# A change to a kernel

A Trainium2 kernel in raw Bass. Each change is traced through the code before it is run; then its result is given, and at the end why.

## The inputs

From the reference program:

~~~python
kernel_name = 'mk_dlrm_tower_d1_rec_r8_5de726'
~~~

The reference program's inputs, by name, type and shape:

~~~text
dense_ctx: float32 [1024, 16]
ids: int32 [1024, 32]
tbl_0: float32 [125000, 64]
tbl_1: float32 [125000, 64]
tbl_2: float32 [12500, 64]
tbl_3: float32 [1250, 64]
tbl_4: float32 [1000, 64]
tbl_5: float32 [1000, 64]
tbl_6: float32 [12500, 64]
tbl_7: float32 [1000, 64]
tbl_8: float32 [1250, 64]
tbl_9: float32 [1250, 64]
tbl_10: float32 [125000, 64]
tbl_11: float32 [12500, 64]
tbl_12: float32 [1250, 64]
tbl_13: float32 [1000, 64]
tbl_14: float32 [12500, 64]
tbl_15: float32 [1250, 64]
tbl_16: float32 [1250, 64]
tbl_17: float32 [1250, 64]
tbl_18: float32 [1000, 64]
tbl_19: float32 [1250, 64]
tbl_20: float32 [1250, 64]
tbl_21: float32 [1250, 64]
tbl_22: float32 [1250, 64]
tbl_23: float32 [1000, 64]
tbl_24: float32 [1000, 64]
tbl_25: float32 [1000, 64]
tbl_26: float32 [1250, 64]
tbl_27: float32 [12500, 64]
tbl_28: float32 [12500, 64]
tbl_29: float32 [1250, 64]
tbl_30: float32 [12500, 64]
tbl_31: float32 [1250, 64]
W_top1: float32 [512, 512]
b_top1: float32 [512]
W_top2: float32 [512, 256]
b_top2: float32 [256]
W_top3: float32 [256, 1]
L0_rec_kernel: float32 [64, 496, 64]
~~~

## The kernel

This version passes the check below. Lines that stand in the diff are not repeated here, as marked.

~~~python
from contextlib import ExitStack
import numpy as np
import concourse.bass as bass
from concourse import mybir
F32 = mybir.dt.float32
F32R = mybir.dt.float32r
I32 = mybir.dt.int32
ALU = mybir.AluOpType
ACT = mybir.ActivationFunctionType
P = 128
BATCH, FIELDS, EMBED, DENSE = 1024, 32, 64, 16
HIDDEN1, HIDDEN2 = 512, 256
HALVES = 2
HB = BATCH // HALVES
# ... lines 15 to 65 stand in the diff
        def sb(name, shape, dt=F32):
            return ctx.enter_context(nc.sbuf_tensor(name, shape, dt))
        def pb(name, shape):
            return ctx.enter_context(nc.psum_tensor(name, shape, F32))
        def sem(name):
            return ctx.enter_context(nc.semaphore(name))
        ids_sb = sb("ids_sb", [P, TILES, FIELDS], I32)
        ident_sb = sb("ident_sb", [P, P])
        sel_sb = sb("sel_sb", [P, GROUP_QUADS, 32])
        b1_sb = sb("b1_sb", [P, MT1])
        b2_sb = sb("b2_sb", [P, MT2])
        w1_sb = sb("w1_sb", [P, GROUPS, HIDDEN1])
        w2_sb = sb("w2_sb", [P, MT1, HIDDEN2])
        w3_sb = sb("w3_sb", [P, MT2])
        gathered = sb("gathered", [P, G_RING, SUBS, P])
# ... lines 81 to 96 stand in the diff
        couple_gathered = [sem(f"couple_gathered{i}") for i in range(G_RING)]
# ... lines 98 to 163 stand in the diff
        def _(pool):
            def gather_couple(n):
                h, m = divmod(n, COUPLES)
                if n >= G_RING:
                    pool.wait_ge(couple_transposed, n - G_RING + 1)
                for s in range(2):
                    for t in range(SUBS):
                        f = 2 * m + s
                        pool.indirect_dma_start(
# ... lines 173 to 378 stand in the diff
            selector[s * EMBED:(s + 1) * EMBED, n, 2 * n + s] = 1.0
    dense = get["dense_ctx"].reshape(P, TILES, DENSE).transpose(2, 1, 0).reshape(DENSE, BATCH)
    arrays = {
        "ids": get["ids"],
        "dense_rows": dense,
        "k_blocks": k_blocks.reshape(EMBED, -1),
        "w1": get["W_top1"][order.ravel()],
        "b1": get["b_top1"].reshape(MT1, P).T,
        "w2": get["W_top2"],
        "b2": get["b_top2"].reshape(MT2, P).T,
        "w3": get["W_top3"].reshape(MT2, P).T,
        "ident": np.eye(P, dtype=np.float32),
        "selector": selector.reshape(P, -1),
    }
    arrays |= {f"tbl_{f}": get[f"tbl_{f}"] for f in range(FIELDS)}
    arrays = {f"in_{name}": np.ascontiguousarray(a) for name, a in arrays.items()}
    nc = bacc.Bacc("TRN2", target_bir_lowering=False, num_devices=1)
    aps = {name[3:]: nc.dram_tensor(name, a.shape, mybir.dt.from_np(a.dtype), kind="ExternalInput").ap()
           for name, a in arrays.items()}
    y = nc.dram_tensor("out_y", (BATCH, 1), F32, kind="ExternalOutput").ap()
    tables = [aps.pop(f"tbl_{f}") for f in range(FIELDS)]
    interaction_tower(nc, tables=tables, y=y, **aps)
    r = run_bass_kernel_spmd(nc, [arrays], core_ids=[0])
    return r.results[0]["out_y"]
~~~

## The check

Each version is built for the chip and then run in the instruction-level simulator with its race detector on. The run must end, and the outputs must be finite and agree with the reference within bounds. A version can fail by a data race, a semaphore race, a deadlock, NaN or inf, wrong values, a read of memory that it has not written, or a refusal by the build. The simulator fills memory that was never written with NaN and refuses most reads of bytes that still belong to an earlier tile.

## Change 1, to the kernel above

~~~diff
--- before.py
+++ after.py
@@ -15,51 +15,79 @@
 SUBS = HB // P
 TILES = BATCH // P
 COUPLES = FIELDS // 2
-BLOCKS = [(j, m) for j in range(1, FIELDS) for m in range((j + 1) // 2)]
+MIXED = 2
+def block_list():
+    blocks = []
+    for m in range(COUPLES):
+        even, odd = 2 * m, 2 * m + 1
+        whole = m - m % 2
+        for j in (even, odd):
+            blocks += [(j, 2 * c, 2 * c + 1, c, m) for c in range(whole)]
+            if m % 2 and j == even:
+                blocks.append((j, 2 * m - 2, 2 * m - 1, m - 1, m))
+        if m % 2:
+            blocks.append((odd, even, odd - 2, COUPLES, m))
+            blocks.append((even - 2, odd, odd - 2, COUPLES + 1, m))
+    return blocks
+BLOCKS = block_list()
 NBLK = len(BLOCKS)
 QUAD = 4
 QUADS = NBLK // QUAD
-DUOS = NBLK // 2
+NPASS = HALVES * QUADS
 GROUP_QUADS = P // (2 * QUAD)
-GROUPS = QUADS // GROUP_QUADS
+GROUPS = -(-QUADS // GROUP_QUADS)
+MT1, MT2 = HIDDEN1 // P, HIDDEN2 // P
+K_RING, S_RING, E_RING, G_RING, Y_RING, B_RING = 3, 6, 4, 7, 4, 3
+LOAD_AHEAD, HI_AHEAD, LO_AHEAD = 7, 3, 2
 CHUNK_QUADS = 4
-CHUNKS = QUADS // CHUNK_QUADS
-MT1, MT2 = HIDDEN1 // P, HIDDEN2 // P
-K_RING, S_RING, E_RING, G_RING, Y_RING, B_RING = 3, 6, 3, 8, 4, 3
-HI_AHEAD, LO_AHEAD = 3, 2
+LOADS = [(h * QUADS + first, min(CHUNK_QUADS, QUADS - first)) for h in range(HALVES)
+         for first in range(0, QUADS, CHUNK_QUADS)]
+LOAD_OF = [(n, x - first) for n, (first, count) in enumerate(LOADS) for x in range(first, first + count)]
+NEEDED = [next((b for b, block in enumerate(BLOCKS) if block[4] == m), 0) for m in range(COUPLES)]
+NEEDED_TO = [max(b for b, block in enumerate(BLOCKS) if block[0] // 2 == m) + 1 for m in range(COUPLES)]
+NCOUPLE = HALVES * COUPLES
+DIRECT = 6
+COUPLE_AHEAD, AHEAD_B = 3, {0: 9, 1: 6, 2: 5, 3: 3, 4: 4, 5: 4, 6: 4, 7: 4}
+def mixed_done(n):
+    h, m = divmod(n, COUPLES)
+    return h * NBLK + NEEDED[m - 1] if m > 1 else 0
+def couple_pass(n):
+    h, m = divmod(n, COUPLES)
+    ahead = 0 if n < DIRECT else AHEAD_B.get(m, COUPLE_AHEAD) if h else COUPLE_AHEAD
+    at = [h * QUADS + NEEDED[m] // QUAD - ahead, couple_pass(n - 1) if n else 0]
+    if n >= E_RING:
+        ph, pm = divmod(n - E_RING, COUPLES)
+        at.append((ph * NBLK + NEEDED_TO[pm] - 1) // QUAD)
+    if m % 2 and mixed_done(n):
+        at.append((mixed_done(n) - 1) // QUAD)
+    return max(at)
+COUPLES_AT = [[n for n in range(NCOUPLE) if couple_pass(n) == x] for x in range(NPASS)]
+def moved_count(n):
+    return sum(k >= DIRECT for k in range(n % E_RING, n + 1, E_RING))
+A1, A2, A3, A4, AE = 16, 70, 84, 96, 3
+GATHER_FROM, GATHER_EVERY, LATE = 20, 3.75, 2.5
+def lo_by_pool(x):
+    return x >= A4 or (A1 <= x < A2 or A3 <= x) and x % AE == 0
+def lo_count(x, pool):
+    return sum(lo_by_pool(k) == pool for k in range(x + 1))
+def gather_pass(n):
+    pace = int(GATHER_FROM + GATHER_EVERY * (n - 11)) if n >= 11 else 0
+    if pace > A2:
+        pace = int(A2 + (pace - A2) * LATE / GATHER_EVERY)
+    return max(pace, couple_pass(n - G_RING) + 1 if n >= G_RING else 0)
+GATHERS_AT = [[n for n in range(NCOUPLE) if gather_pass(n) == x] for x in range(NPASS)]
+def prepared_at(x, ahead):
+    return range(0 if x == 0 else x + ahead, min(x + ahead + 1, NPASS))
+FILLED = [(h * QUADS + min(GROUP_QUADS * (g + 1), QUADS) - 1, h, g) for h in range(HALVES) for g in range(GROUPS)]
 def pair_index(i, j):
     return i * (2 * FIELDS - i - 1) // 2 + j - i - 1
-def z_row(q, s):
-    g, r = divmod(q, GROUP_QUADS * QUAD)
+def z_row(b, s):
+    g, r = divmod(b, GROUP_QUADS * QUAD)
     return g, 32 * (r % QUAD) + 2 * (r // QUAD) + s
-LONE = [q for q, (j, m) in enumerate(BLOCKS) if 2 * m + 1 == j]
-FIRST_BLOCK = [next(q for q, (j, _) in enumerate(BLOCKS) if j // 2 == m) for m in range(COUPLES)]
-END_BLOCK = FIRST_BLOCK[1:] + [NBLK]
-def couple_quad(h, m):
-    need = h * QUADS + FIRST_BLOCK[m] // QUAD
-    ahead = 0 if h == 0 and m < 6 else 2
-    return max(need - ahead, 0)
-COUPLES_AT = [[] for _ in range(HALVES * QUADS)]
-for _h in range(HALVES):
-    for _m in range(COUPLES):
-        COUPLES_AT[couple_quad(_h, _m)].append((_h, _m))
-def lo_by_pool(q):
-    h, n = divmod(q, QUADS)
-    return n >= 40 and n % 3 == 0 if h == 0 else n % 2 == 0 or n >= 36
-def lo_count(q, pool):
-    return sum(lo_by_pool(n) == pool for n in range(q + 1))
-def gather_quad(n):
-    k = n - COUPLES
-    return 0 if k < 0 else 40 + 3 * k if k < 8 else 64 + 4 * (k - 8)
-GATHERS_AT = [[n for n in range(HALVES * COUPLES) if gather_quad(n) == q] for q in range(HALVES * QUADS)]
-HEAD_AT = {QUADS + 3 + n: ("l1", n) for n in range(MT1)}
-HEAD_AT |= {QUADS + 3 + MT1 + 2 + n: ("l2", n) for n in range(MT2)}
-HEAD_AT[QUADS + 3 + MT1 + 2 + MT2 + 2] = ("l3", 0)
-HEAD_STEPS = MT1 + MT2 + 1
-def couples_before(q):
-    return sum(len(couples) for couples in COUPLES_AT[:q + 1])
-def head_pieces_before(q):
-    return sum(at < q for at in HEAD_AT)
+FREE_ROWS = [(GROUPS - 1, 32 * c + 2 * (QUADS % GROUP_QUADS), 32 - 2 * (QUADS % GROUP_QUADS)) for c in range(QUAD)]
+PIECES = [("l1", n) for n in range(MT1)] + [("l2", n) for n in range(MT2)] + [("l3", 0)]
+HEAD_QUADS = [2, 3, 4, 5, 7, 8, 10]
+HEAD_AT = {QUADS + at: i for i, at in enumerate(HEAD_QUADS)}
 def interaction_tower(nc, ids, tables, dense_rows, k_blocks, w1, b1, w2, b2, w3, ident, selector, y):
     ctx = ExitStack()
     with ctx:
@@ -81,16 +109,19 @@
         k_raw = sb("k_raw", [P, K_RING, CHUNK_QUADS, QUAD * P])
         k_hi = sb("k_hi", [P, S_RING, QUAD * P], F32R)
         k_lo = sb("k_lo", [P, S_RING, QUAD * P], F32R)
-        emb = sb("emb", [P, HALVES, COUPLES, HB])
+        emb = sb("emb", [P, HALVES, COUPLES + MIXED, HB])
         split = sb("split", [P, E_RING, 2, HB], F32R)
-        prod = sb("prod", [P, Y_RING, 2 * HB])
+        couple_hi = sb("couple_hi", [P, 2, HB], F32R)
+        couple_lo = sb("couple_lo", [P, 2, HB], F32R)
+        prod = sb("prod", [P, Y_RING, 2, HB])
         z_sb = sb("z_sb", [P, GROUPS, HB])
         h1_sb = sb("h1_sb", [P, MT1, HB])
         h2_sb = sb("h2_sb", [P, MT2, HB])
         y_sb = sb("y_sb", [P, TILES])
-        bil = [pb(f"bil{i}", [P, 2 * HB]) for i in range(B_RING)]
+        bil = [pb(f"bil{i}", [P, 2, HB]) for i in range(B_RING)]
         z_ps = pb("z_ps", [P, HB])
         side_ps = pb("side_ps", [P, HB])
+        bil_banks = [bil[i // 2][:, i % 2, :] for i in range(2 * B_RING)]
         ids_loaded = sem("ids_loaded")
         consts_loaded = sem("consts_loaded")
         head_loaded = sem("head_loaded")
@@ -98,66 +129,72 @@
         k_loaded = [sem(f"k_loaded{i}") for i in range(K_RING)]
         couple_transposed = sem("couple_transposed")
         emb_kept = sem("emb_kept")
+        emb_hi = sem("emb_hi")
+        mixed_kept = sem("mixed_kept")
         emb_lo = sem("emb_lo")
+        emb_moved = [sem(f"emb_moved{i}") for i in range(E_RING)]
         k_hi_ready = sem("k_hi_ready")
         k_lo_by_dve = sem("k_lo_by_dve")
         k_lo_by_pool = sem("k_lo_by_pool")
         block_done = sem("block_done")
         duo_multiplied = sem("duo_multiplied")
-        quad_reduced = sem("quad_reduced")
+        pass_reduced = sem("pass_reduced")
         z_copied = sem("z_copied")
-        dense_placed = [sem(f"dense_placed{g}") for g in range(GROUPS)]
+        dense_placed = sem("dense_placed")
         head_done = sem("head_done")
         head_kept = sem("head_kept")
         y_stored = sem("y_stored")
-        def rows_placed(h, g):
-            return 16 * (h + 1) * sum(z_row(q, 1)[0] == g for q in LONE)
-        def wait_lo(engine, q):
-            if lo_by_pool(q):
-                engine.wait_ge(k_lo_by_pool, lo_count(q, True))
-            else:
-                engine.wait_ge(k_lo_by_dve, lo_count(q, False))
         block = ctx.enter_context(nc.Block())
         @block.sync
         def _(sp):
             sp.dma_start(ids_sb[:, :, :], ids.rearrange("(p t) f -> p t f", p=P)).then_inc(ids_loaded, 16)
-            def load_chunk(n):
+            def load_weights(n):
                 if n >= K_RING:
-                    last = (n - K_RING + 1) * CHUNK_QUADS - 1
+                    last = sum(LOADS[n - K_RING]) - 1
                     sp.wait_ge(k_hi_ready, last + 1)
                     sp.wait_ge(k_lo_by_dve, lo_count(last, False))
                     if lo_count(last, True):
                         sp.wait_ge(k_lo_by_pool, lo_count(last, True))
-                c = n % CHUNKS
-                src = k_blocks[:, c * CHUNK_QUADS * QUAD * P:(c + 1) * CHUNK_QUADS * QUAD * P]
+                first, count = LOADS[n]
+                width = QUAD * P
+                src = k_blocks[:, first % QUADS * width:(first % QUADS + count) * width]
                 for d in range(2):
-                    dst = k_raw[d * EMBED:(d + 1) * EMBED, n % K_RING, :, :].rearrange("p q n -> p (q n)")
+                    dst = k_raw[d * EMBED:(d + 1) * EMBED, n % K_RING, 0:count, :].rearrange("p q n -> p (q n)")
                     sp.dma_start(dst, src).then_inc(k_loaded[n % K_RING], 16)
-            def place_dense(group):
-                h, g = divmod(group, GROUPS)
-                sp.wait_ge(z_copied, group + 1)
-                for f, q in enumerate(LONE):
-                    zg, row = z_row(q, 1)
-                    if zg == g:
-                        sp.dma_start(z_sb[row:row + 1, g, :], dense_rows[f:f + 1, h * HB:(h + 1) * HB])\
-                          .then_inc(dense_placed[g], 16)
-            load_chunk(0)
+            def move_lo(n):
+                sp.wait_ge(emb_lo, n + 1)
+                sp.dma_start(split[EMBED:P, n % E_RING, 0, :].bitcast(F32), couple_lo[0:EMBED, n % 2, :].bitcast(F32))\
+                  .then_inc(emb_moved[n % E_RING], 16)
+                sp.dma_start(split[0:EMBED, n % E_RING, 1, :].bitcast(F32), couple_lo[EMBED:P, n % 2, :].bitcast(F32))\
+                  .then_inc(emb_moved[n % E_RING], 16)
+            def place_dense(h):
+                sp.wait_ge(z_copied, (h + 1) * GROUPS)
+                f = 0
+                for g, row, rows in FREE_ROWS:
+                    sp.dma_start(z_sb[row:row + rows, g, :], dense_rows[f:f + rows, h * HB:(h + 1) * HB])\
+                      .then_inc(dense_placed, 16)
+                    f += rows
+            load_weights(0)
             sp.dma_start(ident_sb[:, :], ident).then_inc(consts_loaded, 16)
             sp.dma_start(sel_sb[:, :, :], selector.rearrange("p (k c) -> p k c", c=32)).then_inc(consts_loaded, 16)
-            load_chunk(1)
-            load_chunk(2)
+            load_weights(1)
+            load_weights(2)
             sp.dma_start(w1_sb[:, :, :], w1.rearrange("(g p) n -> p g n", p=P)).then_inc(head_loaded, 16)
             sp.dma_start(w2_sb[:, :, :], w2.rearrange("(g p) n -> p g n", p=P)).then_inc(head_loaded, 16)
             sp.dma_start(w3_sb[:, :], w3).then_inc(head_loaded, 16)
             sp.dma_start(b1_sb[:, :], b1).then_inc(head_loaded, 16)
             sp.dma_start(b2_sb[:, :], b2).then_inc(head_loaded, 16)
-            for n in range(K_RING, HALVES * CHUNKS):
-                group, left = divmod(n - 3, GROUP_QUADS // CHUNK_QUADS)
-                if left == 0 and group >= 1:
-                    place_dense(group - 1)
-                load_chunk(n)
-            place_dense(HALVES * GROUPS - 1)
-            sp.wait_ge(head_kept, HALVES * HEAD_STEPS)
+            for x in range(NPASS):
+                for n in COUPLES_AT[x]:
+                    if n >= DIRECT:
+                        move_lo(n)
+                if x == QUADS + 1:
+                    place_dense(0)
+                for n, (first, _) in enumerate(LOADS):
+                    if n >= K_RING and first - LOAD_AHEAD == x:
+                        load_weights(n)
+            place_dense(HALVES - 1)
+            sp.wait_ge(head_kept, HALVES * len(PIECES))
             sp.dma_start(y.rearrange("(p t) o -> p (t o)", p=P), y_sb[:, :]).then_inc(y_stored, 16)
             sp.wait_ge(y_stored, 16)
         @block.gpsimd
@@ -173,206 +210,258 @@
                             gathered[:, n % G_RING, t, s * EMBED:(s + 1) * EMBED], None, tables[f],
                             bass.IndirectOffsetOnAxis(ap=ids_sb[:, h * SUBS + t, f:f + 1], axis=0),
                         ).then_inc(couple_gathered[n % G_RING], 16)
-            def split_lo(q):
-                chunk = q // CHUNK_QUADS
-                pool.wait_ge(k_hi_ready, q + 1)
-                pool.tensor_tensor(k_lo[:, q % S_RING, :], k_raw[:, chunk % K_RING, q % CHUNK_QUADS, :],
-                                   k_hi[:, q % S_RING, :].bitcast(F32), ALU.subtract).then_inc(k_lo_by_pool, 1)
+            def split_lo(s):
+                load, at = LOAD_OF[s]
+                pool.wait_ge(k_hi_ready, s + 1)
+                pool.tensor_tensor(k_lo[:, s % S_RING, :], k_raw[:, load % K_RING, at, :],
+                                   k_hi[:, s % S_RING, :].bitcast(F32), ALU.subtract).then_inc(k_lo_by_pool, 1)
             pool.wait_ge(ids_loaded, 16)
-            for q in range(HALVES * QUADS):
-                for n in GATHERS_AT[q]:
+            for x in range(NPASS):
+                for n in GATHERS_AT[x]:
                     gather_couple(n)
-                if q + LO_AHEAD < HALVES * QUADS and lo_by_pool(q + LO_AHEAD):
-                    split_lo(q + LO_AHEAD)
+                for s in prepared_at(x, LO_AHEAD):
+                    if lo_by_pool(s):
+                        split_lo(s)
         @block.scalar
         def _(act):
-            def split_hi(q):
-                chunk = q // CHUNK_QUADS
-                act.wait_ge(k_loaded[chunk % K_RING], 32 * (chunk // K_RING + 1))
-                if q >= S_RING:
-                    act.wait_ge(block_done, QUAD * (q - S_RING + 1))
-                act.activation(k_hi[:, q % S_RING, :], k_raw[:, chunk % K_RING, q % CHUNK_QUADS, :], ACT.Copy)\
+            def split_hi(s):
+                load, at = LOAD_OF[s]
+                act.wait_ge(k_loaded[load % K_RING], 32 * (load // K_RING + 1))
+                if s >= S_RING:
+                    act.wait_ge(block_done, QUAD * (s - S_RING + 1))
+                act.activation(k_hi[:, s % S_RING, :], k_raw[:, load % K_RING, at, :], ACT.Copy)\
                    .then_inc(k_hi_ready, 1)
-            def keep_couple(h, m):
-                n = h * COUPLES + m
+            def keep_couple(n):
+                h, m = divmod(n, COUPLES)
                 act.wait_ge(couple_transposed, n + 1)
                 if n >= E_RING:
                     ph, pm = divmod(n - E_RING, COUPLES)
-                    act.wait_ge(block_done, ph * NBLK + END_BLOCK[pm])
-                act.activation(emb[:, h, m, :], side_ps[:, :], ACT.Copy)
-                if m > 0:
-                    act.activation(split[0:EMBED, n % E_RING, 0, :], side_ps[0:EMBED, :], ACT.Copy)
-                act.activation(split[EMBED:P, n % E_RING, 1, :], side_ps[EMBED:P, :], ACT.Copy).then_inc(emb_kept, 1)
-            def copy_z(group):
-                act.wait_ge(quad_reduced, (group + 1) * GROUP_QUADS)
-                if group >= GROUPS:
-                    act.wait_ge(head_done, (group // GROUPS - 1) * HEAD_STEPS + MT1)
-                act.activation(z_sb[:, group % GROUPS, :], z_ps[:, :], ACT.Copy).then_inc(z_copied, 1)
-            def keep_head(h, kind, n, bank):
-                step = {"l1": n, "l2": MT1 + n, "l3": MT1 + MT2}[kind]
-                act.wait_ge(head_done, h * HEAD_STEPS + step + 1)
-                if kind == "l1":
-                    act.activation(h1_sb[:, n, :], bank, ACT.Relu, bias=b1_sb[:, n:n + 1]).then_inc(head_kept, 1)
-                elif kind == "l2":
-                    act.activation(h2_sb[:, n, :], bank, ACT.Relu, bias=b2_sb[:, n:n + 1]).then_inc(head_kept, 1)
+                    act.wait_ge(block_done, ph * NBLK + NEEDED_TO[pm])
+                if n < DIRECT:
+                    act.activation(emb[:, h, m, :], side_ps[:, :], ACT.Copy).then_inc(emb_kept, 1)
                 else:
-                    act.activation(y_sb[:, h * SUBS:(h + 1) * SUBS], bank[:, 0:SUBS], ACT.Copy).then_inc(head_kept, 1)
-            act.wait_ge(head_loaded, 16 * 5)
-            for q in range(HI_AHEAD):
-                split_hi(q)
-            for q in range(HALVES * QUADS):
-                for h, m in COUPLES_AT[q]:
-                    keep_couple(h, m)
-                if q + HI_AHEAD < HALVES * QUADS:
-                    split_hi(q + HI_AHEAD)
-                if q and q % GROUP_QUADS == 0:
-                    copy_z(q // GROUP_QUADS - 1)
-                if q in HEAD_AT:
-                    keep_head(0, *HEAD_AT[q], side_ps[:, :])
-            copy_z(HALVES * GROUPS - 1)
-            for n in range(MT1):
-                keep_head(HALVES - 1, "l1", n, bil[n // 2][:, n % 2 * HB:(n % 2 + 1) * HB])
-            for n in range(MT2):
-                keep_head(HALVES - 1, "l2", n, bil[2][:, n * HB:(n + 1) * HB])
-            keep_head(HALVES - 1, "l3", 0, side_ps[:, :])
+                    act.activation(emb[:, h, m, :], side_ps[:, :], ACT.Copy)
+                    act.wait_ge(emb_lo, n - 1)
+                    act.activation(couple_hi[:, n % 2, :], side_ps[:, :], ACT.Copy).then_inc(emb_kept, 1)
+                act.activation(split[0:EMBED, n % E_RING, 0, :], side_ps[0:EMBED, :], ACT.Copy)
+                act.activation(split[EMBED:P, n % E_RING, 1, :], side_ps[EMBED:P, :], ACT.Copy).then_inc(emb_hi, 1)
+                if m % 2:
+                    if mixed_done(n):
+                        act.wait_ge(duo_multiplied, (mixed_done(n) + 1) // 2)
+                    act.wait_ge(emb_kept, n)
+                    for i in range(MIXED):
+                        act.activation(emb[0:EMBED, h, COUPLES + i, :], side_ps[i * EMBED:(i + 1) * EMBED, :], ACT.Copy)
+                    for i in range(MIXED):
+                        last = act.activation(emb[EMBED:P, h, COUPLES + i, :], emb[EMBED:P, h, m - 1, :], ACT.Copy)
+                    last.then_inc(mixed_kept, 1)
+            def copy_z(i):
+                last, h, g = FILLED[i]
+                act.wait_ge(pass_reduced, last + 1)
+                if h:
+                    act.wait_ge(head_done, (h - 1) * len(PIECES) + MT1)
+                act.activation(z_sb[:, g, :], z_ps[:, :], ACT.Copy).then_inc(z_copied, 1)
+            def keep_head(h, i, bank):
+                act.wait_ge(head_done, h * len(PIECES) + i + 1)
+                layer, n = PIECES[i]
+                if layer == "l1":
+                    out = act.activation(h1_sb[:, n, :], bank, ACT.Relu, bias=b1_sb[:, n:n + 1])
+                elif layer == "l2":
+                    out = act.activation(h2_sb[:, n, :], bank, ACT.Relu, bias=b2_sb[:, n:n + 1])
+                else:
+                    out = act.activation(y_sb[:, h * SUBS:(h + 1) * SUBS], bank[:, 0:SUBS], ACT.Copy)
+                out.then_inc(head_kept, 1)
+            for x in range(NPASS):
+                if x == 0:
+                    for s in prepared_at(x, HI_AHEAD):
+                        split_hi(s)
+                for n in COUPLES_AT[x]:
+                    keep_couple(n)
+                if x > 0:
+                    for s in prepared_at(x, HI_AHEAD):
+                        split_hi(s)
+                for i, (last, _, _) in enumerate(FILLED):
+                    if last + 1 == x:
+                        copy_z(i)
+                if x == QUADS:
+                    act.wait_ge(head_loaded, 16 * 5)
+                if x in HEAD_AT:
+                    keep_head(0, HEAD_AT[x], side_ps[:, :])
+            copy_z(len(FILLED) - 1)
+            for i in range(len(PIECES)):
+                keep_head(HALVES - 1, i, bil_banks[i % len(bil_banks)])
         @block.vector
         def _(dve):
-            def split_lo(q):
-                chunk = q // CHUNK_QUADS
-                dve.wait_ge(k_hi_ready, q + 1)
-                dve.tensor_tensor(k_lo[:, q % S_RING, :], k_raw[:, chunk % K_RING, q % CHUNK_QUADS, :],
-                                  k_hi[:, q % S_RING, :].bitcast(F32), ALU.subtract).then_inc(k_lo_by_dve, 1)
-            def split_couple(h, m):
-                n = h * COUPLES + m
-                dve.wait_ge(emb_kept, n + 1)
-                if m > 0:
-                    dve.tensor_tensor(split[EMBED:P, n % E_RING, 0, :], emb[0:EMBED, h, m, :],
-                                      split[0:EMBED, n % E_RING, 0, :].bitcast(F32), ALU.subtract)
+            def split_lo(s):
+                load, at = LOAD_OF[s]
+                dve.wait_ge(k_hi_ready, s + 1)
+                dve.tensor_tensor(k_lo[:, s % S_RING, :], k_raw[:, load % K_RING, at, :],
+                                  k_hi[:, s % S_RING, :].bitcast(F32), ALU.subtract).then_inc(k_lo_by_dve, 1)
+            def split_couple(n):
+                h, m = divmod(n, COUPLES)
+                dve.wait_ge(emb_hi, n + 1)
+                dve.tensor_tensor(split[EMBED:P, n % E_RING, 0, :], emb[0:EMBED, h, m, :],
+                                  split[0:EMBED, n % E_RING, 0, :].bitcast(F32), ALU.subtract)
                 dve.tensor_tensor(split[0:EMBED, n % E_RING, 1, :], emb[EMBED:P, h, m, :],
                                   split[EMBED:P, n % E_RING, 1, :].bitcast(F32), ALU.subtract).then_inc(emb_lo, 1)
+            def split_couple_for_dma(n):
+                h, m = divmod(n, COUPLES)
+                dve.wait_ge(emb_kept, n + 1)
+                if moved_count(n - 2):
+                    dve.wait_ge(emb_moved[(n - 2) % E_RING], 32 * moved_count(n - 2))
+                dve.tensor_tensor(couple_lo[:, n % 2, :], emb[:, h, m, :],
+                                  couple_hi[:, n % 2, :].bitcast(F32), ALU.subtract).then_inc(emb_lo, 1)
             def multiply(d):
-                h, first = divmod(2 * d, NBLK)
-                ma, mb = BLOCKS[first][1], BLOCKS[first + 1][1]
+                h, b = divmod(2 * d, NBLK)
+                (_, _, _, ta, _), (_, _, _, tb, last_couple) = BLOCKS[b:b + 2]
                 dve.wait_ge(block_done, 2 * d + 2)
                 if d >= Y_RING:
-                    dve.wait_ge(quad_reduced, (d - Y_RING) // 2 + 1)
-                dve.wait_ge(emb_kept, h * COUPLES + max(BLOCKS[first][0], BLOCKS[first + 1][0]) // 2 + 1)
-                out = prod[:, d % Y_RING, :]
-                if mb > ma:
-                    dve.tensor_tensor(out.rearrange("p (b n) -> p b n", b=2),
-                                      bil[d % B_RING][:, :].rearrange("p (b n) -> p b n", b=2),
-                                      emb[:, h, ma:mb + 1:mb - ma, :], ALU.mult).then_inc(duo_multiplied, 1)
+                    dve.wait_ge(pass_reduced, (d - Y_RING) // 2 + 1)
+                dve.wait_ge(emb_kept, h * COUPLES + last_couple + 1)
+                if max(ta, tb) >= COUPLES:
+                    mixed = [block[4] for block in BLOCKS[b:b + 2] if block[3] >= COUPLES][-1]
+                    dve.wait_ge(mixed_kept, (h * COUPLES + mixed + 1) // 2)
+                out, duo = prod[:, d % Y_RING, :, :], bil[d % B_RING]
+                if tb > ta:
+                    dve.tensor_tensor(out, duo[:, :, :], emb[:, h, ta:tb + 1:tb - ta, :], ALU.mult)\
+                       .then_inc(duo_multiplied, 1)
                 else:
-                    dve.tensor_tensor(out[:, 0:HB], bil[d % B_RING][:, 0:HB], emb[:, h, ma, :], ALU.mult)
-                    dve.tensor_tensor(out[:, HB:2 * HB], bil[d % B_RING][:, HB:2 * HB], emb[:, h, mb, :], ALU.mult)\
+                    dve.tensor_tensor(out[:, 0, :], duo[:, 0, :], emb[:, h, ta, :], ALU.mult)
+                    dve.tensor_tensor(out[:, 1, :], duo[:, 1, :], emb[:, h, tb, :], ALU.mult)\
                        .then_inc(duo_multiplied, 1)
-            for q in range(LO_AHEAD):
-                split_lo(q)
-            for q in range(HALVES * QUADS):
-                for h, m in COUPLES_AT[q]:
-                    if h == 0 and m < 6:
-                        split_couple(h, m)
-                multiply(2 * q)
-                if q + LO_AHEAD < HALVES * QUADS and not lo_by_pool(q + LO_AHEAD):
-                    split_lo(q + LO_AHEAD)
-                multiply(2 * q + 1)
-                for h, m in COUPLES_AT[q]:
-                    if h > 0 or m >= 6:
-                        split_couple(h, m)
+            for x in range(NPASS):
+                for s in prepared_at(x, LO_AHEAD):
+                    if x == 0 and not lo_by_pool(s):
+                        split_lo(s)
+                for n in COUPLES_AT[x]:
+                    if n < DIRECT:
+                        split_couple(n)
+                multiply(2 * x)
+                for s in prepared_at(x, LO_AHEAD):
+                    if x > 0 and not lo_by_pool(s):
+                        split_lo(s)
+                multiply(2 * x + 1)
+                for n in COUPLES_AT[x]:
+                    if n >= DIRECT:
+                        split_couple_for_dma(n)
         @block.tensor
         def _(pe):
-            def transpose_couple(q, h, m):
-                n = h * COUPLES + m
+            def transpose_couple(x, n):
                 pe.wait_ge(couple_gathered[n % G_RING], 16 * 2 * SUBS * (n // G_RING + 1))
                 if n:
-                    pe.wait_ge(emb_kept, n)
-                if head_pieces_before(q):
-                    pe.wait_ge(head_kept, head_pieces_before(q))
+                    pe.wait_ge(emb_hi, n)
+                if n // 2:
+                    pe.wait_ge(mixed_kept, n // 2)
+                tiles = sum(at < x for at in HEAD_AT)
+                if tiles:
+                    pe.wait_ge(head_kept, tiles)
                 for t in range(SUBS):
                     last = pe.transpose(side_ps[:, t * P:(t + 1) * P], gathered[:, n % G_RING, t, :], ident_sb[:, :])
                 last.then_inc(couple_transposed, 1)
-            def bilinear(b):
-                h, q = divmod(b, NBLK)
-                j, _ = BLOCKS[q]
+            def wait_moving(n):
+                if n < DIRECT:
+                    pe.wait_ge(emb_lo, n + 1)
+                else:
+                    pe.wait_ge(emb_hi, n + 1)
+                    pe.wait_ge(emb_moved[n % E_RING], 32 * moved_count(n))
+            def bilinear(x, c):
+                b = QUAD * x + c
+                h, hb = divmod(b, NBLK)
+                j = BLOCKS[hb][0]
                 n = h * COUPLES + j // 2
-                quad, at = divmod(b, QUAD)
-                if at == 0:
-                    wait_lo(pe, quad)
-                if q == 0 or BLOCKS[q - 1][0] // 2 != j // 2:
-                    pe.wait_ge(emb_lo, n + 1)
+                if c == 0:
+                    if lo_by_pool(x):
+                        pe.wait_ge(k_lo_by_pool, lo_count(x, True))
+                    else:
+                        pe.wait_ge(k_lo_by_dve, lo_count(x, False))
+                if hb == 0 or BLOCKS[hb - 1][0] // 2 != j // 2:
+                    wait_moving(n)
                 if b % 2 == 0 and b >= 2 * B_RING:
                     pe.wait_ge(duo_multiplied, b // 2 - B_RING + 1)
-                out = bil[b // 2 % B_RING][:, b % 2 * HB:(b % 2 + 1) * HB]
-                moving = split[:, n % E_RING, j % 2, :]
-                cols = slice(at * P, (at + 1) * P)
-                pe.matmul(out, k_hi[:, quad % S_RING, cols], moving, start=True, stop=False)
-                pe.matmul(out, k_lo[:, quad % S_RING, cols], moving, start=False, stop=True).then_inc(block_done, 1)
-            def reduce_quad(q):
+                out, moving = bil[b // 2 % B_RING][:, b % 2, :], split[:, n % E_RING, j % 2, :]
+                cols = slice(c * P, (c + 1) * P)
+                pe.matmul(out, k_hi[:, x % S_RING, cols], moving, start=True, stop=False)
+                pe.matmul(out, k_lo[:, x % S_RING, cols], moving, start=False, stop=True).then_inc(block_done, 1)
+            def reduce_pass(x):
+                h, q = divmod(x, QUADS)
                 group, k = divmod(q, GROUP_QUADS)
-                pe.wait_ge(duo_multiplied, 2 * q + 2)
-                if k == 0 and group:
-                    pe.wait_ge(z_copied, group)
+                pe.wait_ge(duo_multiplied, 2 * x + 2)
+                if k == 0 and x:
+                    pe.wait_ge(z_copied, h * GROUPS + group)
                 for c in range(QUAD):
-                    d = 2 * q + c // 2
                     last = pe.matmul(z_ps[32 * c:32 * (c + 1), :], sel_sb[:, k, :],
-                                     prod[:, d % Y_RING, c % 2 * HB:(c % 2 + 1) * HB],
-                                     start=k == 0, stop=k == GROUP_QUADS - 1, tile_position=(0, 32 * c))
-                last.then_inc(quad_reduced, 1)
-            def head(h, kind, n, bank):
-                before = h * HEAD_STEPS
-                if kind == "l1":
-                    if h == 0:
-                        pe.wait_ge(head_kept, before + n)
+                                     prod[:, (2 * x + c // 2) % Y_RING, c % 2, :],
+                                     start=k == 0, stop=k == GROUP_QUADS - 1 or q == QUADS - 1, tile_position=(0, 32 * c))
+                last.then_inc(pass_reduced, 1)
+            def head(h, i, bank):
+                layer, n = PIECES[i]
+                pe.wait_ge(head_kept, h * len(PIECES) + i)
+                if layer == "l1":
+                    pe.wait_ge(dense_placed, 16 * len(FREE_ROWS) * (h + 1))
                     for g in range(GROUPS):
-                        pe.wait_ge(z_copied, h * GROUPS + g + 1)
-                        pe.wait_ge(dense_placed[g], rows_placed(h, g))
                         last = pe.matmul(bank, w1_sb[:, g, n * P:(n + 1) * P], z_sb[:, g, :],
                                          start=g == 0, stop=g == GROUPS - 1)
-                elif kind == "l2":
-                    pe.wait_ge(head_kept, before + MT1 + (n if h == 0 else 0))
+                elif layer == "l2":
                     for g in range(MT1):
                         last = pe.matmul(bank, w2_sb[:, g, n * P:(n + 1) * P], h1_sb[:, g, :],
                                          start=g == 0, stop=g == MT1 - 1)
                 else:
-                    pe.wait_ge(head_kept, before + MT1 + MT2)
-                    for t in range(SUBS):
-                        for g in range(MT2):
-                            last = pe.matmul(bank[:, t:t + 1], h2_sb[:, g, t * P:(t + 1) * P], w3_sb[:, g:g + 1],
-                                             start=g == 0, stop=g == MT2 - 1)
+                    outputs(bank)
+                    return
+                last.then_inc(head_done, 1)
+            def outputs(bank):
+                for t in range(SUBS):
+                    for g in range(MT2):
+                        last = pe.matmul(bank[:, t:t + 1], h2_sb[:, g, t * P:(t + 1) * P], w3_sb[:, g:g + 1],
+                                         start=g == 0, stop=g == MT2 - 1)
                 last.then_inc(head_done, 1)
             pe.wait_ge(consts_loaded, 32)
-            for q in range(HALVES * QUADS):
-                for h, m in COUPLES_AT[q]:
-                    transpose_couple(q, h, m)
-                for b in range(QUAD * q, QUAD * (q + 1)):
-                    bilinear(b)
-                if q:
-                    reduce_quad(q - 1)
-                if q in HEAD_AT:
-                    pe.wait_ge(emb_kept, couples_before(q))
-                    head(0, *HEAD_AT[q], side_ps[:, :])
-            reduce_quad(HALVES * QUADS - 1)
-            pe.wait_ge(duo_multiplied, HALVES * DUOS)
-            for n in range(MT1):
-                head(HALVES - 1, "l1", n, bil[n // 2][:, n % 2 * HB:(n % 2 + 1) * HB])
+            for x in range(NPASS):
+                for n in COUPLES_AT[x]:
+                    transpose_couple(x, n)
+                for c in range(QUAD):
+                    bilinear(x, c)
+                if x:
+                    reduce_pass(x - 1)
+                if x == QUADS:
+                    pe.wait_ge(head_loaded, 16 * 5)
+                if x in HEAD_AT:
+                    couples = sum(len(couples) for couples in COUPLES_AT[:x + 1])
+                    pe.wait_ge(emb_hi, couples)
+                    pe.wait_ge(mixed_kept, couples // 2)
+                    head(0, HEAD_AT[x], side_ps[:, :])
+            reduce_pass(NPASS - 1)
+            pe.wait_ge(duo_multiplied, 2 * NPASS)
+            done = (HALVES - 1) * len(PIECES)
+            for g in range(GROUPS):
+                pe.wait_ge(z_copied, (HALVES - 1) * GROUPS + g + 1)
+                if g == GROUPS - 1:
+                    pe.wait_ge(dense_placed, 16 * len(FREE_ROWS) * HALVES)
+                for n in range(MT1):
+                    last = pe.matmul(bil_banks[n], w1_sb[:, g, n * P:(n + 1) * P], z_sb[:, g, :],
+                                     start=g == 0, stop=g == GROUPS - 1)
+                    if g == GROUPS - 1:
+                        last.then_inc(head_done, 1)
             for n in range(MT2):
-                head(HALVES - 1, "l2", n, bil[2][:, n * HB:(n + 1) * HB])
-            head(HALVES - 1, "l3", 0, side_ps[:, :])
+                for g in range(MT1):
+                    pe.wait_ge(head_kept, done + g + 1)
+                    last = pe.matmul(bil_banks[MT1 + n], w2_sb[:, g, n * P:(n + 1) * P], h1_sb[:, g, :],
+                                     start=g == 0, stop=g == MT1 - 1)
+                last.then_inc(head_done, 1)
+            pe.wait_ge(head_kept, done + MT1 + MT2)
+            outputs(bil_banks[0])
 def kernel(**inputs):
     import concourse.bacc as bacc
     from concourse.bass_utils import run_bass_kernel_spmd
     get = {k: np.asarray(v) for k, v in inputs.items()}
     k = get["L0_rec_kernel"]
-    k_blocks = np.zeros((EMBED, NBLK, 2, EMBED), k.dtype)
-    for q, (j, m) in enumerate(BLOCKS):
-        for s in range(2):
-            if 2 * m + s < j:
-                k_blocks[:, q, s] = k[:, pair_index(2 * m + s, j)]
-    order = np.zeros((GROUPS, P), np.int64)
-    for q, (j, m) in enumerate(BLOCKS):
-        for s in range(2):
-            i = 2 * m + s
-            order[z_row(q, s)] = pair_index(i, j) if i < j else FIELDS * (FIELDS - 1) // 2 + LONE.index(q)
+    k_blocks = np.empty((EMBED, NBLK, 2, EMBED), k.dtype)
+    order = np.full((GROUPS, P), -1, np.int64)
+    for b, (j, above, below, _, _) in enumerate(BLOCKS):
+        for s, i in enumerate((above, below)):
+            pair = pair_index(min(i, j), max(i, j))
+            k_blocks[:, b, s] = k[:, pair] if i < j else k[:, pair].T
+            order[z_row(b, s)] = pair
+    order[order < 0] = FIELDS * (FIELDS - 1) // 2 + np.arange(DENSE)
     selector = np.zeros((P, GROUP_QUADS, 32), np.float32)
     for n in range(GROUP_QUADS):
         for s in range(2):
~~~

### Trace

1. The hunks, in order.
 - Constants: `BLOCKS` is rebuilt by `block_list()`. `E_RING` goes 3 to 4 and `G_RING` 8 to 7. `LOADS`, `couple_pass`, `COUPLES_AT` and `FREE_ROWS` are new.
 - Buffers: `emb` gains `MIXED` tiles. `couple_hi` and `couple_lo` are new. `prod` and `bil` become 3-D.
 - Semaphores: `emb_hi`, `mixed_kept`, `emb_moved` and a single `dense_placed`.
 - SP: `load_weights`, `move_lo`, `place_dense`.
 - Pool: gathers and `split_lo` by pass.
 - ACT: `keep_couple` with mixed tiles, `copy_z`, `keep_head`.
 - DVE: `split_couple`, `split_couple_for_dma`, `multiply`.
 - PE: `transpose_couple`, `wait_moving`, `bilinear`, `reduce_pass`, the head.
 - Host: `k_blocks`, `order`.

2. Counts. Even m gives 2m blocks and odd m gives 2m+1, so the total is 240 + 8 = 248. `QUADS` is 62, `NPASS` 124, `GROUPS` 4, and the last group holds 14 quads. The free rows are 4 per column group, 16 in all, equal to `DENSE`. The 248 blocks of two pairs make 496 = 32·31/2. Counts agree.

3. Are the mixed blocks the right pairs? For odd m, `(odd, even, odd - 2, COUPLES, m)` covers (2m, 2m+1) and (2m-1, 2m+1). The next covers (2m-2, 2m+1) and (2m-2, 2m-1), with field 2m-2 moving. Tile 16 holds field 2m above field 2m-1, and tile 17 holds field 2m+1 above field 2m-1. `keep_couple` writes the tops from the `side_ps` halves and the bottoms from `emb[EMBED:P, h, m - 1, :]`. The host transposes K where i > j, so the values match.

4. SBUF space, in bytes per partition. Is it near the limit?
 - `ids_sb` 1024, `ident_sb` 512, `sel_sb` 2048, `b1_sb` 16, `b2_sb` 8: 3608.
 - `w1_sb` 8192, `w2_sb` 4096, `w3_sb` 8: 15904.
 - `gathered` 7·4·128·4 = 14336: 30240.
 - `k_raw` 3·4·512·4 = 24576: 54816.
 - `k_hi` and `k_lo`, 12288 each: 79392.
 - `emb` 2·18·512·4 = 73728: 153120.
 - `split` 4·2·512·4 = 16384: 169504.
 - `couple_hi` and `couple_lo`, 4096 each: 177696.
 - `prod` 4·2·512·4 = 16384: 194080.
 - `z_sb` 8192, `h1_sb` 8192, `h2_sb` 4096, `y_sb` 32: 214592.

5. The Trainium skill (SBUF) gives 224 KiB active per partition and about 208 KiB usable once the 16 KiB DMA-descriptor scratch is reserved; 208 KiB is 212992. The new total stands 1600 bytes above. The old kernel had `emb` 65536, `gathered` 16384, `split` 12288 and no couple buffers. That is 18432 less, 196160, which fits. All tensors enter one `ExitStack` and live together, so nothing is freed early. These kernels issue gathers from the Pool queue, whose descriptor rings occupy that scratch. The allocation appears not to fit, subject to the word "about".

6. PSUM: `bil` takes 3·4096, `z_ps` 2048 and `side_ps` 2048, which is 16384 and exactly 8 banks. `bil_banks` gives six single-bank views, and pieces 0 to 5 use distinct banks. `outputs(bil_banks[0])` follows `head_kept` at `done + MT1 + MT2`, so bank 0 has been read by then.

7. The schedule. The first blocks of couples 1, 2, 3, 4, 5, 6, 7 are 0, 3, 7, 14, 22, 33, 45. In half 0, couples 0, 1, 2 fall on pass 0, couple 3 on pass 1, couple 4 on pass 3, couples 5 and 6 on pass 5, couple 7 on pass 8. Does couple 7 block? `mixed_done(7)` is 33, so ACT waits for `duo_multiplied` 17, made in pass 8. PE transposes only couple 7 there and goes on to blocks 32 and 33, and DVE multiplies them. It proceeds.

8. The half boundary. Couple 18 has ring predecessor 14 with `NEEDED_TO[14]` 248, hence pass 61. Couple 19 has `mixed_done` 248 + 3 = 251, and 250 // 4 = 62, hence pass 62. For couple 20 the candidates are 62 + 3 - 4 = 61, the previous couple's 62, and (248 + 3 - 1) // 4 = 62. So couples 19 and 20 share pass 62.

9. Can PE pass both transposes? `transpose_couple(62, 20)` has `pe.wait_ge(mixed_kept, n // 2)`, which is 10. The tenth increment is the one at the end of `keep_couple(19)`. Before it ACT executes `act.wait_ge(duo_multiplied, (mixed_done(n) + 1) // 2)`, which is 126. Duo 125 needs blocks 250 and 251, which PE issues in pass 62 only after its transposes. PE waits for ACT, ACT for DVE, DVE for PE: a cycle that holds on every schedule, if the kernel gets that far.

10. Other places.
 - `couple_lo` reuse waits for `emb_moved` of n-2, and `couple_hi` reuse waits for `emb_lo` n-1; both close.
 - `emb_moved[slot]` is awaited at the full 32 per move, and the next move into a slot follows `block_done` of its old user.
 - The DMAs in `move_lo` read and write F32 views on both sides, so no cast is asked of SP.
 - `dense_placed` is awaited at 64 and then 128, both full totals. `place_dense(1)` follows `z_copied` 8, while half 0's `z_sb` readers precede those copies through `head_done`.
 - ACT's copy of `emb[EMBED:P, h, m - 1, :]` waits for `emb_kept` n. That count covers couples up to n-1, the one read.

11. Weighing. Two faults stand: the SBUF total of 214592 bytes against about 212992, and the cycle in pass 62. The allocation comes while the kernel is built, before any instruction runs, so it would be met first. The cycle does not depend on the exact space limit and would stop the run should the allocation fit. The forecast is a refusal by the build for lack of SBUF, with a deadlock as the next likeliest result.

Verdict before the run: the build refuses it (chance of passing: 4 in 100).

### Result

The version was refused by the build.

~~~text
AssertionError: ran out of SBUF while allocating tensor h2_sb (dt.float32[128, 2, 512]); need 4096B, have 2304B (base=227040, top=229344)
  line 489, in kernel: interaction_tower(nc, tables=tables, y=y, **aps)
  line 119, in interaction_tower: h2_sb = sb("h2_sb", [P, MT2, HB])
  line 95, in sb: return ctx.enter_context(nc.sbuf_tensor(name, shape, dt))
~~~

## Trying a fix

Steps 4 and 5 found the shortage: `h2_sb` needs 4096 bytes with 2304 left, and `y_sb` needs 32 more. `Y_RING` 3 returns 4096 bytes of `prod`. Step 9's cycle would follow; couple 20 must go one pass after `mixed_done(19)`.

~~~diff
--- before.py
+++ after.py
@@ -38,5 +38,5 @@
 GROUPS = -(-QUADS // GROUP_QUADS)
 MT1, MT2 = HIDDEN1 // P, HIDDEN2 // P
-K_RING, S_RING, E_RING, G_RING, Y_RING, B_RING = 3, 6, 4, 7, 4, 3
+K_RING, S_RING, E_RING, G_RING, Y_RING, B_RING = 3, 6, 4, 7, 3, 3
 LOAD_AHEAD, HI_AHEAD, LO_AHEAD = 7, 3, 2
 CHUNK_QUADS = 4
@@ -61,4 +61,6 @@
     if m % 2 and mixed_done(n):
         at.append((mixed_done(n) - 1) // QUAD)
+    if n and m % 2 == 0 and mixed_done(n - 1):
+        at.append((mixed_done(n - 1) - 1) // QUAD + 1)
     return max(at)
 COUPLES_AT = [[n for n in range(NCOUPLE) if couple_pass(n) == x] for x in range(NPASS)]
~~~

At `h2_sb` 6400 bytes remain for 4128. Only couple 20 moves, to pass 63; its first block is in pass 65. With `Y_RING` 3, duo 2x+1 waits for `reduce_pass(x - 1)`, which PE issues after pass x's blocks and which needs only duo 2x-1 and an earlier `copy_z`, so no cycle opens. The remaining risk is a hidden race or value error in the rewritten tower. Chance of passing: 80 in 100.

The patched version passed the check.

The run confirms the space and that no cycle is left; it was not on a chip. The patch cures both faults; neither hunk was tested alone. It gives up a `prod` slot and a pass of couple 20's lead. "must go one pass after `mixed_done(19)`" is too strong: that is block count 251, made in pass 62, and the mixed tops could instead be copied from `emb`, freeing `side_ps` sooner.

## Why change 1 failed

All tensors enter one `ExitStack` and live together, so their sum must fit beside the scratch that the Trainium skill's SBUF page describes; the old kernel was 18432 bytes smaller. Second rule: an engine may not wait, before issuing a block, for work that needs that block's product. Formerly `keep_couple` had no wait on `duo_multiplied`, which is one link of the new cycle.

On a chip. The build refuses this version, so no program exists and nothing reaches a chip.

The trace in hindsight. The forecast was right, and steps 4 and 5 decided it. Once `y_sb` is counted, the message puts the shortage at 1824 bytes against the trace's 1600, so the doubt about "about" is settled. Step 1 has two slips that do not bear on the fault: `prod` goes from three dimensions to four (only `bil` becomes 3-D), and `COUPLES_AT` is rebuilt, not new.

The second fault, in steps 8 and 9, recounts correctly, but no run showed it, since the build stopped first. The patched version does not have it: `couple_pass` now puts couple 20 on pass 63, so PE issues blocks 250 and 251 before it waits for `mixed_kept` 10.

To carry over. When a change adds resident tiles or deepens a ring in a kernel whose SBUF tensors all live in one stack, add up every tensor in bytes, plus the 16 KiB scratch, against 224 KiB, and leave room for small padding. A build refusal can hide a deadlock, so trace the waits of each pass as well.
